# Start-up loads redistributed between the DMA queues, PE warm-up transposes, and a separate vector-engine epilogue for the final row tile

A Trainium2 kernel in raw Bass, reviewed for correctness before it was run.

## The reference

~~~python
import numpy as np
import jax
import jax.numpy as jnp
def _softmax(x, axis=-1):
    return jax.nn.softmax(x, axis=axis)
def _gelu(x):
    return jax.nn.gelu(x, approximate=True)
def _silu(x):
    return jax.nn.silu(x)
def _sigmoid(x):
    return jax.nn.sigmoid(x)
def _layernorm(x, axis=-1, eps=1e-05):
    m = jnp.mean(x, axis=axis, keepdims=True)
    v = jnp.var(x, axis=axis, keepdims=True)
    return (x - m) / jnp.sqrt(v + eps)
def _scatter_add(tgt, idx, src, axis=0):
    return tgt.at[idx].add(src)
def _segment_sum(src, seg, n):
    return jax.ops.segment_sum(src, seg, n)
kernel_name = 'mk_adj_resnorm_d1_adj_r2_4f5836'
def setup_inputs(seed: int=0):
    np.random.seed(seed)
    _w = jnp.asarray
    def _rec_inputs():
        import jax
        import jax.numpy as jnp
        _gk = jax.random.key(seed)
        x = -0.0005207 + 1.001 * jax.random.normal(jax.random.fold_in(_gk, 1), (4096, 128), jnp.float32)
        _a = jax.random.bernoulli(jax.random.fold_in(_gk, 2), 0.000976562, (4096, 4096))
        _a = jnp.logical_or(_a, jnp.swapaxes(_a, -1, -2))
        _a = jnp.logical_or(_a, jnp.eye(4096, dtype=bool))
        adj = _a.astype(jnp.int32)
        return (x, adj)
    x, adj = _rec_inputs()
    def _L0_gnn_setup():
        import math
        import jax, jax.numpy as jnp
        import numpy as np
        N = 4096
        F_IN = 128
        F_OUT = 128
        key = jax.random.key(seed)
        ks = jax.random.split(key, 9)
        s = 1.0 / math.sqrt(F_IN)
        return {'x': jax.random.normal(ks[0], (N, F_IN), dtype=jnp.float32), 'adj': jax.random.randint(ks[1], (N, N), 0, 2, dtype=jnp.int32), 'Wq': jax.random.uniform(ks[2], (F_OUT, F_IN), jnp.float32, -s, s), 'bq': jax.random.uniform(ks[3], (F_OUT,), jnp.float32, -s, s), 'Wk': jax.random.uniform(ks[4], (F_OUT, F_IN), jnp.float32, -s, s), 'bk': jax.random.uniform(ks[5], (F_OUT,), jnp.float32, -s, s), 'Wv': jax.random.uniform(ks[6], (F_OUT, F_IN), jnp.float32, -s, s), 'bv': jax.random.uniform(ks[7], (F_OUT,), jnp.float32, -s, s)}
    _L0_gnn_all = _L0_gnn_setup()
    _L0_gnn_in = {k: v for k, v in _L0_gnn_all.items() if k in ('Wq', 'bq', 'Wk', 'bk', 'Wv', 'bv')}
    del _L0_gnn_all
    return {'x': x, 'adj': adj, 'L0_gnn_Wq': _L0_gnn_in['Wq'], 'L0_gnn_bq': _L0_gnn_in['bq'], 'L0_gnn_Wk': _L0_gnn_in['Wk'], 'L0_gnn_bk': _L0_gnn_in['bk'], 'L0_gnn_Wv': _L0_gnn_in['Wv'], 'L0_gnn_bv': _L0_gnn_in['bv']}
def reference(x, adj, L0_gnn_Wq, L0_gnn_bq, L0_gnn_Wk, L0_gnn_bk, L0_gnn_Wv, L0_gnn_bv):
    import jax
    import jax.numpy as jnp
    def _L0_gnn_ref(x, adj, Wq, bq, Wk, bk, Wv, bv):
        import math
        import jax, jax.numpy as jnp
        import numpy as np
        N = 4096
        F_IN = 128
        F_OUT = 128
        q = x @ Wq.T + bq
        k = x @ Wk.T + bk
        v = x @ Wv.T + bv
        d = q.shape[-1]
        scores = q @ k.T / jnp.sqrt(jnp.asarray(d, q.dtype))
        neg = jnp.asarray(-9000000000000000.0, scores.dtype)
        scores = jnp.where(adj > 0, scores, neg)
        attention = jax.nn.softmax(scores, axis=-1)
        att = attention @ v
        return jax.nn.elu(att)
    x = _layernorm(x + _L0_gnn_ref(x, adj, L0_gnn_Wq, L0_gnn_bq, L0_gnn_Wk, L0_gnn_bk, L0_gnn_Wv, L0_gnn_bv), axis=-1)
    return x
_drawn_inputs = setup_inputs
def setup_inputs(seed=0):
    import zlib
    import numpy as np
    out = dict(_drawn_inputs(seed))
    spreads = {}
    factors = {'L0_gnn_bq': 8.0, 'L0_gnn_bk': 8.0}
    for name, (base, spread) in spreads.items():
        noise = np.random.default_rng([zlib.crc32(name.encode()), seed]).standard_normal(out[name].shape)
        drawn = base * np.exp(spread * noise) if base else spread * noise
        out[name] = jnp.asarray(drawn.astype(out[name].dtype))
    for name, factor in factors.items():
        out[name] = (out[name] * factor).astype(out[name].dtype)
    return out
~~~

## The kernel before

This version passed the check below.

~~~python
import math
from contextlib import ExitStack
import concourse.bass as bass
from concourse import mybir
ALU = mybir.AluOpType
ACT = mybir.ActivationFunctionType
AX_X = mybir.AxisListType.X
F32 = mybir.dt.float32
F16 = mybir.dt.float16
I32 = mybir.dt.int32
P = 128
STEPS = 8
BANK = 512
PIECE = 2 * BANK
MASKED = -9000000000000000.0
EPS = 1e-5
LOG_P_SCALE = 15.0 * math.log(2.0)
DMA_COLS = (PIECE, BANK,)
BY_DMA = len(DMA_COLS)
FIRST_PE = sum(DMA_COLS) // BANK
PE_GROUPS = STEPS - FIRST_PE
T_AT = {3: 4, 4: 6, 5: 7, 6: 8, 7: 10}
PV_ORDER = (3, 4, 5, 6, 0, 7, 1, 2)
POOL_OPS = 11
HAS_ATT, HAS_Y, HAS_MEAN = 2, 5, 6
def attention_kernel(nc, x, adj, wq, bq, wk, bk, wv, bv, out):
    N, D = x.shape
    TILES = N // P
    PIECES = N // PIECE
    BLOCKS = BANK // P
    SCALE = float(D) ** -0.5
    VW = 2 * D + 2
    assert D == P and N == STEPS * BANK and TILES % 2 == 0
    with ExitStack() as ctx:
        def sb(name, shape, dt):
            return ctx.enter_context(nc.sbuf_tensor(name, shape, dt))
        def psum(name, shape):
            return ctx.enter_context(nc.psum_tensor(name, shape, F32))
        def sem(name):
            return ctx.enter_context(nc.semaphore(name))
        ps_scores = [psum(f"ps_scores{n}", [P, PIECE]) for n in range(2)]
        ps_t = [psum(f"ps_t{n}", [P, BANK]) for n in range(2)]
        ps_out = [psum(f"ps_out{n}", [P, BANK]) for n in range(2)]
        x_rows = sb("x_rows", [P, TILES, D], F32)
        x_t = sb("x_t", [P, N], F32)
        w_rows = sb("w_rows", [P, 3, D], F32)
        w_t = sb("w_t", [P, 3, D], F32)
        b_cols = sb("b_cols", [P, 2], F32)
        bv_rows = sb("bv_rows", [P, D], F32)
        ident = sb("ident", [P, P], F32)
        q_hi = sb("q_hi", [P, N], F16)
        q_lo = sb("q_lo", [P, N], F16)
        k_hi = sb("k_hi", [P, N], F16)
        k_lo = sb("k_lo", [P, N], F16)
        v_parts = sb("v_parts", [P, TILES, VW], F16)
        v_sb = sb("v_sb", [P, 2, BLOCKS, D], F32)
        adj_sb = [sb(f"adj{n}", [P, N], I32) for n in range(2)]
        mask_sb = [a[:, :].bitcast(F32) for a in adj_sb]
        s_sb = [sb(f"scores{n}", [P, N], F32) for n in range(2)]
        max_parts = sb("max_parts", [P, 2, PIECES], F32)
        neg_max = sb("neg_max", [P, 2], F32)
        p_hi = sb("p_hi", [P, PE_GROUPS, BANK], F16)
        p_lo = sb("p_lo", [P, PE_GROUPS, BANK], F16)
        p_rows = [sb(f"p_rows{c}", [P, 2 * DMA_COLS[c]], F16) for c in range(BY_DMA)]
        p_turned = [[sb(f"p_turned{c}_{n}", [P, 2 * DMA_COLS[c] // P, P], F16) for n in range(2)] for c in range(BY_DMA)]
        max_raw = sb("max_raw", [P, 2], F32)
        recip = sb("recip", [P, 2], F32)
        att2 = sb("att2", [P, 2, 2 * D], F32)
        att_sum = sb("att_sum", [P, 2, D], F32)
        att = sb("att", [P, 2, D], F32)
        neg = sb("neg", [P, 2, D], F32)
        pos = sb("pos", [P, 2, D], F32)
        exp_neg = sb("exp_neg", [P, 2, D], F32)
        res = sb("res", [P, 2, D], F32)
        y = sb("y", [P, 2, D], F32)
        act_junk = sb("act_junk", [P, D], F32)
        y_sum = sb("y_sum", [P, 2], F32)
        neg_mean = sb("neg_mean", [P, 2], F32)
        sq_sum = sb("sq_sum", [P, 2], F32)
        var = sb("var", [P, 2], F32)
        rstd = sb("rstd", [P, 2], F32)
        stat_consts = sb("stat_consts", [P, 5], F32)
        expm1 = sb("expm1", [P, 2, D], F32)
        var_eps = sb("var_eps", [P, 2], F32)
        centred = sb("centred", [P, 2, D], F32)
        y_out = sb("y_out", [P, 2, D], F32)
        w_in = sem("w_in")
        b_in = sem("b_in")
        bv_in = sem("bv_in")
        x_in = [sem(f"x_in{n}") for n in range(4)]
        consts_set = sem("consts_set")
        ident_set = sem("ident_set")
        wt_ready = sem("wt_ready")
        wt_copied = sem("wt_copied")
        xt_ready = sem("xt_ready")
        xt_copied = sem("xt_copied")
        proj_ready = sem("proj_ready")
        proj_hi = sem("proj_hi")
        proj_lo = sem("proj_lo")
        v_ready = sem("v_ready")
        v_copied = sem("v_copied")
        v_lo = sem("v_lo")
        adj_in = [[sem(f"adj_in{n}_{c}") for c in range(PIECES)] for n in range(2)]
        mask_ready = sem("mask_ready")
        scores_ready = sem("scores_ready")
        masked_ready = sem("masked_ready")
        max_found = sem("max_found")
        max_ready = sem("max_ready")
        exp_done = sem("exp_done")
        pt_ready = sem("pt_ready")
        phi_ready = sem("phi_ready")
        plo_ready = sem("plo_ready")
        masking_begun = sem("masking_begun")
        turn_begun = sem("turn_begun")
        rows_hi = sem("rows_hi")
        rows_lo = sem("rows_lo")
        turned = [sem(f"turned{c}") for c in range(BY_DMA)]
        pv_done = sem("pv_done")
        recip_ready = sem("recip_ready")
        att_ready = sem("att_ready")
        relu_ready = sem("relu_ready")
        expneg_ready = sem("expneg_ready")
        ysum_ready = sem("ysum_ready")
        sqsum_ready = sem("sqsum_ready")
        pool_done = sem("pool_done")
        stored = [sem(f"stored{n}") for n in range(2)]
        x_tiled = x.rearrange("(t p) d -> p t d", p=P)
        adj_tiled = adj.rearrange("(t p) m -> t p m", p=P)
        out_tiled = out.rearrange("(t p) d -> t p d", p=P)
        XQ = TILES // 4
        def ps_xt(g):
            return ps_scores[g // 2 % 2][:, g % 2 * BANK:(g % 2 + 1) * BANK]
        ps_proj = ps_t + ps_out
        proj = [("q", 0, 3)] + [("k", g, g % 4) for g in range(STEPS)]
        AHEAD = len(proj)
        proj += [("q", g, g % 2) for g in range(1, STEPS)]
        def q_at(t):
            return [AHEAD + t - 4] if 0 <= t - 4 < STEPS - 1 else []
        def v_at(t):
            return [t - 1] if 0 <= t - 1 < STEPS else []
        def user_before(n):
            return max([m + 1 for m in range(n) if proj[m][2] == proj[n][2]], default=0)
        def last_user(bank):
            return 1 + max(n for n, p in enumerate(proj) if p[2] == bank)
        def ps_v(g):
            return ps_out[g % 2]
        def pv_count(i, g):
            return STEPS * i + PV_ORDER.index(g) + 1
        def exp_count(i, c):
            return PIECES * i + c + 1
        def bank_of(s, g):
            return (PE_GROUPS * s + g - FIRST_PE) % 2
        block = ctx.enter_context(nc.Block())
        @block.sync
        def _(sp):
            for n in range(4):
                if n == 1:
                    sp.dma_start(w_rows[:, 1, :], wk).then_inc(w_in, 16)
                    sp.dma_start(w_rows[:, 0, :], wq).then_inc(w_in, 16)
                    sp.dma_start(w_rows[:, 2, :], wv).then_inc(w_in, 16)
                sp.dma_start(x_rows[:, n * XQ:(n + 1) * XQ, :], x_tiled[:, n * XQ:(n + 1) * XQ, :]).then_inc(x_in[n], 16)
            def load_piece(i, slot, c, first):
                if not first:
                    sp.wait_ge(masked_ready, PIECES * (i - 2) + c + 1)
                cols = slice(c * PIECE, (c + 1) * PIECE)
                sp.dma_start(adj_sb[slot][:, cols], adj_tiled[i, :, cols]).then_inc(adj_in[slot][c], 16)
            def load(i, slot):
                for c in range(PIECES):
                    load_piece(i, slot, c, True)
            def store(i, slot):
                sp.wait_ge(pool_done, POOL_OPS * (i + 1))
                sp.dma_start(out_tiled[i], y_out[:, slot, :]).then_inc(stored[slot], 16)
            def turn(i, s, c):
                sp.wait_ge(rows_lo, BY_DMA * i + c + 1)
                sp.sem_inc(turn_begun, 1)
                sp.dma_start_transpose(p_turned[c][s][:, :, :], p_rows[c][:, :]).then_inc(turned[c], 16)
            def period(p, n, head=True, turns=True, stores=True, loads=True):
                if head:
                    load_piece(p + 1, 1 - n, 3, False)
                if stores:
                    store(p - 4, n)
                if loads:
                    load_piece(p + 2, n, 0, False)
                if loads:
                    load_piece(p + 2, n, 1, False)
                if turns:
                    turn(p - 1, 1 - n, 0)
                if loads:
                    load_piece(p + 2, n, 2, False)
                if turns:
                    turn(p - 1, 1 - n, 1)
            load(0, 0)
            load(1, 1)
            period(0, 0, head=False, turns=False, stores=False)
            period(1, 1, stores=False)
            period(2, 0, stores=False)
            period(3, 1, stores=False)
            with sp.Fori(2, TILES // 2 - 1) as pair:
                for n in range(2):
                    period(2 * pair + n, n)
            period(TILES - 2, 0, loads=False)
            period(TILES - 1, 1, head=False, loads=False)
            period(TILES, 0, head=False, loads=False)
            period(TILES + 1, 1, head=False, turns=False, loads=False)
            for i in range(TILES - 2, TILES):
                store(i, i % 2)
            for n in range(2):
                sp.wait_ge(stored[n], 16 * (TILES // 2))
        @block.gpsimd
        def _(pool):
            nc.gpsimd.memset(ident[:, :], 0.0).then_inc(consts_set, 1)
            for n, value in enumerate((-1.0 / D, 1.0 / D, EPS, -0.5, -1.0)):
                nc.gpsimd.memset(stat_consts[:, n:n + 1], value).then_inc(consts_set, 1)
            nc.gpsimd.memset(v_parts[:, :, 2 * D:VW], 1.0).then_inc(consts_set, 1)
            pool.wait_ge(consts_set, 7)
            nc.gpsimd.affine_select(out=ident[:, :], in_=ident[:, :], compare_op=ALU.not_equal, fill=1.0,
                                    base=0, pattern=[[-1, P]], channel_multiplier=1).then_inc(ident_set, 1)
            for g in range(STEPS):
                rows = slice(g * BLOCKS, (g + 1) * BLOCKS)
                pool.wait_ge(v_copied, 2 * g + 2)
                nc.gpsimd.tensor_tensor(v_parts[:, rows, 0:D], v_sb[:, g % 2], v_parts[:, rows, D:2 * D],
                                        ALU.subtract).then_inc(v_lo, 1)
            def low_rows(i, s, c):
                pool.wait_ge(rows_hi, BY_DMA * i + c + 1)
                w = DMA_COLS[c]
                nc.gpsimd.tensor_tensor(p_rows[c][:, w:], s_sb[s][:, c * PIECE:c * PIECE + w], p_rows[c][:, 0:w],
                                        ALU.subtract).then_inc(rows_lo, 1)
            def finish_y(i, s, first):
                base = POOL_OPS * i
                if not first:
                    pool.wait_ge(stored[s], 8 * (i - s))
                pool.wait_ge(att_ready, i + 1)
                nc.gpsimd.tensor_tensor(att_sum[:, s, :], att2[:, s, 0:D], att2[:, s, D:2 * D], ALU.add).then_inc(pool_done, 1)
                pool.wait_ge(pool_done, base + 1)
                nc.gpsimd.tensor_tensor(att[:, s, :], att_sum[:, s, :], bv_rows[:, :], ALU.add).then_inc(pool_done, 1)
                pool.wait_ge(relu_ready, 2 * i + 1)
                nc.gpsimd.tensor_tensor(res[:, s, :], pos[:, s, :], x_rows[:, bass.ds(i, 1), :], ALU.add).then_inc(pool_done, 1)
                pool.wait_ge(expneg_ready, i + 1)
                nc.gpsimd.tensor_tensor(expm1[:, s, :], exp_neg[:, s, :], stat_consts[:, 4:5].to_broadcast([P, D]),
                                        ALU.add).then_inc(pool_done, 1)
                pool.wait_ge(pool_done, base + 4)
                nc.gpsimd.tensor_tensor(y[:, s, :], res[:, s, :], expm1[:, s, :], ALU.add).then_inc(pool_done, 1)
            def finish_norm(i, s):
                one = slice(s, s + 1)
                base = POOL_OPS * i
                pool.wait_ge(ysum_ready, i + 1)
                nc.gpsimd.tensor_tensor(neg_mean[:, one], y_sum[:, one], stat_consts[:, 0:1], ALU.mult).then_inc(pool_done, 1)
                pool.wait_ge(pool_done, base + 6)
                nc.gpsimd.tensor_tensor(centred[:, s, :], y[:, s, :], neg_mean[:, one].to_broadcast([P, D]),
                                        ALU.add).then_inc(pool_done, 1)
                pool.wait_ge(sqsum_ready, i + 1)
                nc.gpsimd.tensor_tensor(var[:, one], sq_sum[:, one], stat_consts[:, 1:2], ALU.mult).then_inc(pool_done, 1)
                pool.wait_ge(pool_done, base + 8)
                nc.gpsimd.tensor_tensor(var_eps[:, one], var[:, one], stat_consts[:, 2:3], ALU.add).then_inc(pool_done, 1)
                pool.wait_ge(pool_done, base + 9)
                nc.gpsimd.tensor_tensor(rstd[:, one], var_eps[:, one], stat_consts[:, 3:4], ALU.pow).then_inc(pool_done, 1)
                pool.wait_ge(pool_done, base + 10)
                nc.gpsimd.tensor_tensor(y_out[:, s, :], centred[:, s, :], rstd[:, one].to_broadcast([P, D]),
                                        ALU.mult).then_inc(pool_done, 1)
            def period(p, n, has_rows=True, has_end=True, first=False):
                if has_end:
                    finish_y(p - 3, 1 - n, first)
                if has_rows:
                    low_rows(p - 1, 1 - n, 0)
                if has_end:
                    finish_norm(p - 3, 1 - n)
                if has_rows:
                    low_rows(p - 1, 1 - n, 1)
            period(1, 1, has_end=False)
            period(2, 0, has_end=False)
            pool.wait_ge(bv_in, 16)
            period(3, 1, first=True)
            period(4, 0, first=True)
            period(5, 1)
            with pool.Fori(3, TILES // 2) as pair:
                for n in range(2):
                    period(2 * pair + n, n)
            period(TILES, 0)
            period(TILES + 1, 1, has_rows=False)
            period(TILES + 2, 0, has_rows=False)
        @block.scalar
        def _(act):
            act.dma_start(b_cols[:, 0:1], bq.rearrange("(p a) -> p a", a=1)).then_inc(b_in, 16)
            act.dma_start(b_cols[:, 1:2], bk.rearrange("(p a) -> p a", a=1)).then_inc(b_in, 16)
            act.dma_start(bv_rows[:, :], bv.rearrange("(a d) -> a d", a=1).to_broadcast([P, D])).then_inc(bv_in, 16)
            def copy_x(g):
                act.wait_ge(xt_ready, g + 1)
                nc.scalar.activation(x_t[:, g * BANK:(g + 1) * BANK], ps_xt(g), ACT.Copy).then_inc(xt_copied, 1)
            def high_of_projection(n):
                which, g, bank = proj[n]
                cols = slice(g * BANK, (g + 1) * BANK)
                act.wait_ge(proj_ready, n + 1)
                if which == "k":
                    ins = nc.scalar.activation(k_hi[:, cols], ps_proj[bank][:, :], ACT.Identity, bias=b_cols[:, 1:2])
                else:
                    ins = nc.scalar.activation(q_hi[:, cols], ps_proj[bank][:, :], ACT.Identity, bias=b_cols[:, 0:1])
                ins.then_inc(proj_hi, 1)
            def copy_v(g):
                act.wait_ge(v_ready, g + 1)
                if g >= 2:
                    act.wait_ge(v_lo, g - 1)
                v = ps_v(g)[:, :].rearrange("p (b d) -> p b d", d=D)
                nc.scalar.activation(v_sb[:, g % 2], v, ACT.Copy).then_inc(v_copied, 1)
                nc.scalar.activation(v_parts[:, g * BLOCKS:(g + 1) * BLOCKS, D:2 * D], v, ACT.Copy).then_inc(v_copied, 1)
            copy_x(0)
            copy_x(1)
            act.wait_ge(wt_ready, 1)
            nc.scalar.activation(w_t[:, :, :], ps_t[0][:, 0:3 * D].rearrange("p (n d) -> p n d", d=D), ACT.Copy).then_inc(wt_copied, 1)
            act.wait_ge(b_in, 16 * 2)
            for g in range(2, STEPS + 2):
                if g < STEPS:
                    copy_x(g)
                if g == 2:
                    high_of_projection(0)
                high_of_projection(g - 1)
            def exp_piece(i, s, c):
                if c == 0:
                    act.wait_ge(max_ready, i + 1)
                cols = slice(c * PIECE, (c + 1) * PIECE)
                nc.scalar.activation(s_sb[s][:, cols], s_sb[s][:, cols], ACT.Exp,
                                     bias=neg_max[:, s:s + 1]).then_inc(exp_done, 1)
            def high_part(i, s, g, first):
                k = g - FIRST_PE
                act.wait_ge(pt_ready, PE_GROUPS * i + k + 1)
                if not first:
                    act.wait_ge(pv_done, pv_count(i - 1, g))
                nc.scalar.activation(p_hi[:, k, :], ps_t[bank_of(s, g)][:, :], ACT.Copy).then_inc(phi_ready, 1)
            def high_rows(i, s, c, first):
                w = DMA_COLS[c]
                act.wait_ge(exp_done, exp_count(i, c))
                if not first:
                    act.wait_ge(turned[c], 16 * i)
                nc.scalar.activation(p_rows[c][:, 0:w], s_sb[s][:, c * PIECE:c * PIECE + w], ACT.Copy).then_inc(rows_hi, 1)
            def attention(i, s):
                act.wait_ge(recip_ready, i + 1)
                nc.scalar.activation(att2[:, s, :], ps_out[s][:, 0:2 * D], ACT.Copy, scale=recip[:, s:s + 1]).then_inc(att_ready, 1)
            def elu_exp(i, s):
                act.wait_ge(pool_done, POOL_OPS * i + HAS_ATT)
                nc.scalar.activation(pos[:, s, :], att[:, s, :], ACT.Relu).then_inc(relu_ready, 1)
                nc.scalar.activation(neg[:, s, :], att[:, s, :], ACT.Relu, scale=-1.0).then_inc(relu_ready, 1)
                act.wait_ge(relu_ready, 2 * i + 2)
                nc.scalar.activation(exp_neg[:, s, :], neg[:, s, :], ACT.Exp, scale=-1.0).then_inc(expneg_ready, 1)
            def row_sum(i, s):
                act.wait_ge(pool_done, POOL_OPS * i + HAS_Y)
                nc.scalar.activation(act_junk[:, :], y[:, s, :], ACT.Copy, accum_out=y_sum[:, s:s + 1]).then_inc(ysum_ready, 1)
            def square_sum(i, s):
                act.wait_ge(pool_done, POOL_OPS * i + HAS_MEAN)
                nc.scalar.activation(act_junk[:, :], y[:, s, :], ACT.Square, bias=neg_mean[:, s:s + 1],
                                     accum_out=sq_sum[:, s:s + 1]).then_inc(sqsum_ready, 1)
            def period(p, n, has_1=True, has_2=True, has_3=True, warm=True):
                for j in range(STEPS):
                    if not warm:
                        for g in v_at(STEPS * p + j):
                            copy_v(g)
                        for m in q_at(STEPS * p + j):
                            high_of_projection(m)
                    if j == 0 and has_3:
                        attention(p - 3, 1 - n)
                    for g in range(FIRST_PE, STEPS):
                        if T_AT[g] + 1 == j + STEPS and has_2:
                            high_part(p - 2, n, g, not warm and p == 2)
                        if T_AT[g] + 1 == j and has_1:
                            high_part(p - 1, 1 - n, g, not warm and p == 1)
                    if j == 2 and has_1:
                        high_rows(p - 1, 1 - n, 0, not warm and p == 1)
                    if j == 4 and has_1:
                        high_rows(p - 1, 1 - n, 1, not warm and p == 1)
                    if j % 2 == 1 and has_1:
                        exp_piece(p - 1, 1 - n, j // 2)
                    if j == 2 and has_3:
                        elu_exp(p - 3, 1 - n)
                    if j == 4 and has_3:
                        row_sum(p - 3, 1 - n)
                    if j == 6 and has_3:
                        square_sum(p - 3, 1 - n)
            period(0, 0, has_1=False, has_2=False, has_3=False, warm=False)
            period(1, 1, has_2=False, has_3=False, warm=False)
            period(2, 0, has_3=False, warm=False)
            period(3, 1)
            with act.Fori(2, TILES // 2) as pair:
                for n in range(2):
                    period(2 * pair + n, n)
            period(TILES, 0)
            period(TILES + 1, 1, has_1=False)
            period(TILES + 2, 0, has_1=False, has_2=False)
        @block.vector
        def _(dve):
            def low_of_projection(n):
                which, g, bank = proj[n]
                cols = slice(g * BANK, (g + 1) * BANK)
                dve.wait_ge(proj_hi, n + 1)
                if which == "k":
                    ins = nc.vector.scalar_tensor_tensor(out=k_lo[:, cols], in0=ps_proj[bank][:, :], scalar=b_cols[:, 1:2],
                                                         in1=k_hi[:, cols], op0=ALU.add, op1=ALU.subtract)
                else:
                    ins = nc.vector.scalar_tensor_tensor(out=q_lo[:, cols], in0=ps_proj[bank][:, :], scalar=b_cols[:, 0:1],
                                                         in1=q_hi[:, cols], op0=ALU.add, op1=ALU.subtract)
                ins.then_inc(proj_lo, 1)
            def mask_piece(i, s, c):
                cols = slice(c * PIECE, (c + 1) * PIECE)
                dve.wait_ge(adj_in[s][c], 8 * (i - s) + 16)
                nc.vector.tensor_scalar(mask_sb[s][:, cols], adj_sb[s][:, cols], 0.0, MASKED / SCALE,
                                        ALU.is_le, ALU.mult).then_inc(mask_ready, 1)
            def masked_piece(i, s, c, first):
                cols = slice(c * PIECE, (c + 1) * PIECE)
                if not first:
                    if c < BY_DMA:
                        dve.wait_ge(rows_lo, BY_DMA * (i - 2) + c + 1)
                    if 2 * c + 1 >= FIRST_PE:
                        dve.wait_ge(pt_ready, PE_GROUPS * (i - 2) + 2 * c + 2 - FIRST_PE)
                dve.wait_ge(mask_ready, PIECES * i + c + 1)
                dve.wait_ge(scores_ready, PIECES * i + c + 1)
                dve.sem_inc(masking_begun, 1)
                nc.vector.tensor_tensor_reduce(out=s_sb[s][:, cols], in0=ps_scores[c % 2][:, :], in1=mask_sb[s][:, cols],
                                               scale=SCALE, scalar=-3.0e38, op0=ALU.add, op1=ALU.max,
                                               accum_out=max_parts[:, s, c:c + 1]).then_inc(masked_ready, 1)
            def row_max(i, s):
                dve.wait_ge(masked_ready, PIECES * (i + 1))
                nc.vector.tensor_reduce(max_raw[:, s:s + 1], max_parts[:, s, :], AX_X, ALU.max,
                                        negate=True).then_inc(max_found, 1)
                dve.wait_ge(max_found, i + 1)
                nc.vector.tensor_scalar(neg_max[:, s:s + 1], max_raw[:, s:s + 1], LOG_P_SCALE, None,
                                        ALU.add).then_inc(max_ready, 1)
            def low_part(i, s, g):
                k = g - FIRST_PE
                dve.wait_ge(phi_ready, PE_GROUPS * i + k + 1)
                nc.vector.tensor_tensor(p_lo[:, k, :], ps_t[bank_of(s, g)][:, :], p_hi[:, k, :],
                                        ALU.subtract).then_inc(plo_ready, 1)
            def reciprocal(i, s):
                dve.wait_ge(pv_done, STEPS * (i + 1))
                nc.vector.reciprocal(recip[:, s:s + 1], ps_out[s][:, 2 * D:2 * D + 1]).then_inc(recip_ready, 1)
            def period(p, n, has_scores=True, has_1=True, has_2=True, warm=True, makes_mask=True):
                for j in range(STEPS):
                    if not warm:
                        for m in q_at(STEPS * p + j):
                            low_of_projection(m)
                    for g in range(FIRST_PE, STEPS):
                        if T_AT[g] + 1 == j + STEPS and has_2:
                            low_part(p - 2, n, g)
                        if T_AT[g] + 1 == j and has_1:
                            low_part(p - 1, 1 - n, g)
                    if j == 7 and has_2:
                        reciprocal(p - 2, n)
                    if j % 2 == 1 and has_scores:
                        masked_piece(p, n, j // 2, not warm and p < 2)
                        if makes_mask:
                            mask_piece(p + 1, 1 - n, j // 2)
                    if j == 7 and has_scores:
                        row_max(p, n)
            for n in range(AHEAD):
                low_of_projection(n)
                if n >= AHEAD - PIECES:
                    mask_piece(0, 0, n - AHEAD + PIECES)
            period(0, 0, has_1=False, has_2=False, warm=False)
            period(1, 1, has_2=False, warm=False)
            with dve.Fori(1, TILES // 2 - 1) as pair:
                for n in range(2):
                    period(2 * pair + n, n)
            period(TILES - 2, 0)
            period(TILES - 1, 1, makes_mask=False)
            period(TILES, 0, has_scores=False)
            period(TILES + 1, 1, has_scores=False, has_1=False)
        @block.tensor
        def _(pe):
            def project(n):
                which, g, bank = proj[n]
                if user_before(n):
                    pe.wait_ge(proj_lo, user_before(n))
                nc.tensor.matmul(ps_proj[bank][:, :], w_t[:, "qk".index(which), :], x_t[:, g * BANK:(g + 1) * BANK],
                                 start=True, stop=True).then_inc(proj_ready, 1)
            def project_v(g):
                if g < 2:
                    pe.wait_ge(proj_lo, last_user(2 + g))
                else:
                    pe.wait_ge(v_copied, 2 * g - 2)
                for b in range(BLOCKS):
                    t = g * BLOCKS + b
                    last = nc.tensor.matmul(ps_v(g)[:, b * D:(b + 1) * D], x_t[:, t * P:(t + 1) * P], w_t[:, 2, :],
                                            start=True, stop=True)
                last.then_inc(v_ready, 1)
            def transpose_x(g):
                if g % 2 == 0:
                    pe.wait_ge(x_in[g // 2], 16)
                if g >= 4:
                    pe.wait_ge(xt_copied, g - 3)
                for b in range(BLOCKS):
                    last = nc.tensor.transpose(ps_xt(g)[:, b * P:(b + 1) * P], x_rows[:, g * BLOCKS + b, :], ident[:, :])
                last.then_inc(xt_ready, 1)
            pe.wait_ge(ident_set, 1)
            transpose_x(0)
            transpose_x(1)
            pe.wait_ge(w_in, 16 * 3)
            for n in range(3):
                last = nc.tensor.transpose(ps_t[0][:, n * D:(n + 1) * D], w_rows[:, n, :], ident[:, :])
            last.then_inc(wt_ready, 1)
            for g in range(2, STEPS + 2):
                if g < STEPS:
                    transpose_x(g)
                if g == 2:
                    pe.wait_ge(wt_copied, 1)
                    pe.wait_ge(xt_copied, 1)
                    project(0)
                pe.wait_ge(xt_copied, g - 1)
                project(g - 1)
            def scores(i, j, first):
                c = j // 2
                place = ps_scores[c % 2][:, j % 2 * BANK:(j % 2 + 1) * BANK]
                cols = slice(j * BANK, (j + 1) * BANK)
                rows = bass.ds(i * P, P)
                if j % 2 == 0 and not (first and c < 2):
                    pe.wait_ge(masked_ready, PIECES * i + c - 1)
                if first:
                    pe.wait_ge(proj_lo, j + 2)
                nc.tensor.matmul(place, q_hi[:, rows], k_hi[:, cols], start=True, stop=False)
                nc.tensor.matmul(place, q_hi[:, rows], k_lo[:, cols], start=False, stop=False)
                last = nc.tensor.matmul(place, q_lo[:, rows], k_hi[:, cols], start=False, stop=True)
                if j % 2 == 1:
                    last.then_inc(scores_ready, 1)
            def transposes(i, s, g, first):
                k = g - FIRST_PE
                bank = bank_of(s, g)
                pe.wait_ge(exp_done, exp_count(i, g // 2))
                if first and k < 2:
                    pe.wait_ge(proj_lo, last_user(bank))
                else:
                    pe.wait_ge(plo_ready, PE_GROUPS * i + k - 1)
                for b in range(BLOCKS):
                    kb = g * BLOCKS + b
                    last = nc.tensor.transpose(ps_t[bank][:, b * P:(b + 1) * P], s_sb[s][:, kb * P:(kb + 1) * P], ident[:, :])
                last.then_inc(pt_ready, 1)
            def values(i, s, g, first):
                if g >= FIRST_PE:
                    pe.wait_ge(plo_ready, PE_GROUPS * i + g - FIRST_PE + 1)
                elif g % 2 == 0 or pv_count(0, g - 1) > pv_count(0, g):
                    pe.wait_ge(turned[g // 2], 16 * i + 16)
                if g == PV_ORDER[0] and not first:
                    pe.wait_ge(att_ready, i - 1)
                if first:
                    pe.wait_ge(v_copied, 2 * STEPS)
                    pe.wait_ge(v_lo, STEPS)
                for b in range(BLOCKS):
                    k = g * BLOCKS + b
                    if g >= FIRST_PE:
                        high = p_hi[:, g - FIRST_PE, b * P:(b + 1) * P]
                        low = p_lo[:, g - FIRST_PE, b * P:(b + 1) * P]
                    else:
                        high = p_turned[g // 2][s][:, g % 2 * BLOCKS + b, :]
                        low = p_turned[g // 2][s][:, DMA_COLS[g // 2] // P + g % 2 * BLOCKS + b, :]
                    nc.tensor.matmul(ps_out[s][:, 0:2 * D + 1], high, v_parts[:, k, 0:2 * D + 1],
                                     start=(g == PV_ORDER[0] and b == 0), stop=False)
                    last = nc.tensor.matmul(ps_out[s][:, D:2 * D + 1], low, v_parts[:, k, D:2 * D + 1],
                                            start=False, stop=(g == PV_ORDER[-1] and b == BLOCKS - 1))
                last.then_inc(pv_done, 1)
            def period(p, n, has_scores=True, has_1=True, has_2=True, warm=True):
                for j in range(STEPS):
                    if has_scores:
                        scores(p, j, not warm and p == 0)
                    if not warm:
                        for g in v_at(STEPS * p + j):
                            project_v(g)
                        for m in q_at(STEPS * p + j):
                            project(m)
                    for g in range(FIRST_PE, STEPS):
                        if T_AT[g] == j + STEPS and has_2:
                            transposes(p - 2, n, g, False)
                        if T_AT[g] == j and has_1:
                            transposes(p - 1, 1 - n, g, not warm)
                    if j < 7 and has_2:
                        values(p - 2, n, PV_ORDER[j + 1], False)
                    if j == 7 and has_1:
                        values(p - 1, 1 - n, PV_ORDER[0], not warm)
            period(0, 0, has_1=False, has_2=False, warm=False)
            period(1, 1, has_2=False, warm=False)
            pe.wait_ge(proj_lo, len(proj))
            pe.wait_ge(v_lo, STEPS)
            period(2, 0)
            period(3, 1)
            with pe.Fori(2, TILES // 2) as pair:
                for n in range(2):
                    period(2 * pair + n, n)
            period(TILES, 0, has_scores=False)
            period(TILES + 1, 1, has_scores=False, has_1=False)
_INS = ["x", "adj", "L0_gnn_Wq", "L0_gnn_bq", "L0_gnn_Wk", "L0_gnn_bk", "L0_gnn_Wv", "L0_gnn_bv"]
def kernel(**inputs):
    import numpy as _np
    import concourse.bacc as _bacc
    from concourse.bass_utils import run_bass_kernel_spmd as _run
    nc = _bacc.Bacc("TRN2", target_bir_lowering=False, num_devices=1)
    arrays, args = {}, []
    for name in _INS:
        a = _np.ascontiguousarray(inputs[name])
        arrays[f"in_{name}_dram"] = a
        args.append(nc.dram_tensor(f"in_{name}_dram", a.shape, mybir.dt.from_np(a.dtype), kind="ExternalInput").ap())
    out = nc.dram_tensor("out_0_dram", inputs["x"].shape, F32, kind="ExternalOutput").ap()
    attention_kernel(nc, *args, out)
    r = _run(nc, [arrays], core_ids=[0])
    return r.results[0]["out_0_dram"]
~~~

## The change

The change shortens both ends of the kernel. At the start, x arrives in five chunks with two small ones first, the weights move to the Activation queue, the biases move to the SP queue, and nine throwaway transposes keep TensorE busy while data arrives. At the end, the last row tile no longer passes through the Pool/ACT epilogue. `finish_last` does it mostly on VectorE with fused operations and `bn_stats`/`bn_aggr`, using ACT only for the exponential and Pool only for the power.

~~~diff
--- before.py
+++ after.py
@@ -21,8 +21,11 @@
 PE_GROUPS = STEPS - FIRST_PE
 T_AT = {3: 4, 4: 6, 5: 7, 6: 8, 7: 10}
 PV_ORDER = (3, 4, 5, 6, 0, 7, 1, 2)
 POOL_OPS = 11
+LAST_OPS = 10
+WARM_UP = 9
+X_CHUNKS = ((0, 1), (1, 2), (2, 4), (4, 6), (6, 8))
 HAS_ATT, HAS_Y, HAS_MEAN = 2, 5, 6
 def attention_kernel(nc, x, adj, wq, bq, wk, bk, wv, bv, out):
     N, D = x.shape
     TILES = N // P
@@ -83,12 +86,14 @@
         expm1 = sb("expm1", [P, 2, D], F32)
         var_eps = sb("var_eps", [P, 2], F32)
         centred = sb("centred", [P, 2, D], F32)
         y_out = sb("y_out", [P, 2, D], F32)
+        moment_parts = sb("moment_parts", [P, 6], F32)
+        moments = sb("moments", [P, 2], F32)
         w_in = sem("w_in")
         b_in = sem("b_in")
         bv_in = sem("bv_in")
-        x_in = [sem(f"x_in{n}") for n in range(4)]
+        x_in = [sem(f"x_in{n}") for n in range(len(X_CHUNKS))]
         consts_set = sem("consts_set")
         ident_set = sem("ident_set")
         wt_ready = sem("wt_ready")
         wt_copied = sem("wt_copied")
@@ -122,13 +127,15 @@
         expneg_ready = sem("expneg_ready")
         ysum_ready = sem("ysum_ready")
         sqsum_ready = sem("sqsum_ready")
         pool_done = sem("pool_done")
+        last_done = sem("last_done")
+        last_exp = sem("last_exp")
+        last_rstd = sem("last_rstd")
         stored = [sem(f"stored{n}") for n in range(2)]
         x_tiled = x.rearrange("(t p) d -> p t d", p=P)
         adj_tiled = adj.rearrange("(t p) m -> t p m", p=P)
         out_tiled = out.rearrange("(t p) d -> t p d", p=P)
-        XQ = TILES // 4
         def ps_xt(g):
             return ps_scores[g // 2 % 2][:, g % 2 * BANK:(g % 2 + 1) * BANK]
         ps_proj = ps_t + ps_out
         proj = [("q", 0, 3)] + [("k", g, g % 4) for g in range(STEPS)]
@@ -152,14 +159,15 @@
             return (PE_GROUPS * s + g - FIRST_PE) % 2
         block = ctx.enter_context(nc.Block())
         @block.sync
         def _(sp):
-            for n in range(4):
+            for n, (begin, end) in enumerate(X_CHUNKS):
+                tiles = slice(begin * BLOCKS, end * BLOCKS)
+                sp.dma_start(x_rows[:, tiles, :], x_tiled[:, tiles, :]).then_inc(x_in[n], 16)
                 if n == 1:
-                    sp.dma_start(w_rows[:, 1, :], wk).then_inc(w_in, 16)
-                    sp.dma_start(w_rows[:, 0, :], wq).then_inc(w_in, 16)
-                    sp.dma_start(w_rows[:, 2, :], wv).then_inc(w_in, 16)
-                sp.dma_start(x_rows[:, n * XQ:(n + 1) * XQ, :], x_tiled[:, n * XQ:(n + 1) * XQ, :]).then_inc(x_in[n], 16)
+                    sp.dma_start(b_cols[:, 0:1], bq.rearrange("(p a) -> p a", a=1)).then_inc(b_in, 16)
+                    sp.dma_start(b_cols[:, 1:2], bk.rearrange("(p a) -> p a", a=1)).then_inc(b_in, 16)
+            sp.dma_start(bv_rows[:, :], bv.rearrange("(a d) -> a d", a=1).to_broadcast([P, D])).then_inc(bv_in, 16)
             def load_piece(i, slot, c, first):
                 if not first:
                     sp.wait_ge(masked_ready, PIECES * (i - 2) + c + 1)
                 cols = slice(c * PIECE, (c + 1) * PIECE)
@@ -201,10 +209,11 @@
             period(TILES - 2, 0, loads=False)
             period(TILES - 1, 1, head=False, loads=False)
             period(TILES, 0, head=False, loads=False)
             period(TILES + 1, 1, head=False, turns=False, loads=False)
-            for i in range(TILES - 2, TILES):
-                store(i, i % 2)
+            store(TILES - 2, 0)
+            sp.wait_ge(last_done, LAST_OPS)
+            sp.dma_start(out_tiled[TILES - 1], y_out[:, 1, :]).then_inc(stored[1], 16)
             for n in range(2):
                 sp.wait_ge(stored[n], 16 * (TILES // 2))
         @block.gpsimd
         def _(pool):
@@ -276,14 +285,15 @@
                 for n in range(2):
                     period(2 * pair + n, n)
             period(TILES, 0)
             period(TILES + 1, 1, has_rows=False)
-            period(TILES + 2, 0, has_rows=False)
+            pool.wait_ge(last_done, 9)
+            nc.gpsimd.tensor_tensor(rstd[:, 1:2], var_eps[:, 1:2], stat_consts[:, 3:4], ALU.pow).then_inc(last_rstd, 1)
         @block.scalar
         def _(act):
-            act.dma_start(b_cols[:, 0:1], bq.rearrange("(p a) -> p a", a=1)).then_inc(b_in, 16)
-            act.dma_start(b_cols[:, 1:2], bk.rearrange("(p a) -> p a", a=1)).then_inc(b_in, 16)
-            act.dma_start(bv_rows[:, :], bv.rearrange("(a d) -> a d", a=1).to_broadcast([P, D])).then_inc(bv_in, 16)
+            act.dma_start(w_rows[:, 1, :], wk).then_inc(w_in, 16)
+            act.dma_start(w_rows[:, 0, :], wq).then_inc(w_in, 16)
+            act.dma_start(w_rows[:, 2, :], wv).then_inc(w_in, 16)
             def copy_x(g):
                 act.wait_ge(xt_ready, g + 1)
                 nc.scalar.activation(x_t[:, g * BANK:(g + 1) * BANK], ps_xt(g), ACT.Copy).then_inc(xt_copied, 1)
             def high_of_projection(n):
@@ -381,9 +391,10 @@
                 for n in range(2):
                     period(2 * pair + n, n)
             period(TILES, 0)
             period(TILES + 1, 1, has_1=False)
-            period(TILES + 2, 0, has_1=False, has_2=False)
+            act.wait_ge(last_done, 4)
+            nc.scalar.activation(exp_neg[:, 1, :], neg[:, 1, :], ACT.Exp).then_inc(last_exp, 1)
         @block.vector
         def _(dve):
             def low_of_projection(n):
                 which, g, bank = proj[n]
@@ -428,9 +439,38 @@
                                         ALU.subtract).then_inc(plo_ready, 1)
             def reciprocal(i, s):
                 dve.wait_ge(pv_done, STEPS * (i + 1))
                 nc.vector.reciprocal(recip[:, s:s + 1], ps_out[s][:, 2 * D:2 * D + 1]).then_inc(recip_ready, 1)
-            def period(p, n, has_scores=True, has_1=True, has_2=True, warm=True, makes_mask=True):
+            def finish_last(i, s):
+                one = slice(s, s + 1)
+                dve.wait_ge(pv_done, STEPS * (i + 1))
+                nc.vector.reciprocal(recip[:, one], ps_out[s][:, 2 * D:2 * D + 1]).then_inc(last_done, 1)
+                dve.wait_ge(last_done, 1)
+                dve.wait_ge(bv_in, 16)
+                nc.vector.scalar_tensor_tensor(out=att_sum[:, s, :], in0=ps_out[s][:, 0:D], scalar=recip[:, one],
+                                               in1=bv_rows[:, :], op0=ALU.mult, op1=ALU.add).then_inc(last_done, 1)
+                dve.wait_ge(last_done, 2)
+                nc.vector.scalar_tensor_tensor(out=att[:, s, :], in0=ps_out[s][:, D:2 * D], scalar=recip[:, one],
+                                               in1=att_sum[:, s, :], op0=ALU.mult, op1=ALU.add).then_inc(last_done, 1)
+                dve.wait_ge(last_done, 3)
+                nc.vector.tensor_scalar(neg[:, s, :], att[:, s, :], 0.0, None, ALU.min).then_inc(last_done, 1)
+                nc.vector.scalar_tensor_tensor(out=res[:, s, :], in0=att[:, s, :], scalar=0.0, in1=x_rows[:, i, :],
+                                               op0=ALU.max, op1=ALU.add).then_inc(last_done, 1)
+                dve.wait_ge(last_exp, 1)
+                dve.wait_ge(last_done, 5)
+                nc.vector.scalar_tensor_tensor(out=y[:, s, :], in0=exp_neg[:, s, :], scalar=-1.0, in1=res[:, s, :],
+                                               op0=ALU.add, op1=ALU.add).then_inc(last_done, 1)
+                dve.wait_ge(last_done, 6)
+                nc.vector.bn_stats(moment_parts[:, :], y[:, s, :]).then_inc(last_done, 1)
+                dve.wait_ge(last_done, 7)
+                nc.vector.bn_aggr(moments[:, :], moment_parts[:, :]).then_inc(last_done, 1)
+                dve.wait_ge(last_done, 8)
+                nc.vector.tensor_scalar(var_eps[:, one], moments[:, 1:2], EPS, None, ALU.add).then_inc(last_done, 1)
+                dve.wait_ge(last_rstd, 1)
+                dve.wait_ge(stored[s], 16 * (i // 2))
+                nc.vector.tensor_scalar(y_out[:, s, :], y[:, s, :], moments[:, 0:1], rstd[:, one],
+                                        ALU.subtract, ALU.mult).then_inc(last_done, 1)
+            def period(p, n, has_scores=True, has_1=True, has_2=True, warm=True, makes_mask=True, last=False):
                 for j in range(STEPS):
                     if not warm:
                         for m in q_at(STEPS * p + j):
                             low_of_projection(m)
@@ -438,9 +478,9 @@
                         if T_AT[g] + 1 == j + STEPS and has_2:
                             low_part(p - 2, n, g)
                         if T_AT[g] + 1 == j and has_1:
                             low_part(p - 1, 1 - n, g)
-                    if j == 7 and has_2:
+                    if j == 7 and has_2 and not last:
                         reciprocal(p - 2, n)
                     if j % 2 == 1 and has_scores:
                         masked_piece(p, n, j // 2, not warm and p < 2)
                         if makes_mask:
@@ -458,9 +498,10 @@
                     period(2 * pair + n, n)
             period(TILES - 2, 0)
             period(TILES - 1, 1, makes_mask=False)
             period(TILES, 0, has_scores=False)
-            period(TILES + 1, 1, has_scores=False, has_1=False)
+            period(TILES + 1, 1, has_scores=False, has_1=False, last=True)
+            finish_last(TILES - 1, 1)
         @block.tensor
         def _(pe):
             def project(n):
                 which, g, bank = proj[n]
@@ -478,16 +519,19 @@
                     last = nc.tensor.matmul(ps_v(g)[:, b * D:(b + 1) * D], x_t[:, t * P:(t + 1) * P], w_t[:, 2, :],
                                             start=True, stop=True)
                 last.then_inc(v_ready, 1)
             def transpose_x(g):
-                if g % 2 == 0:
-                    pe.wait_ge(x_in[g // 2], 16)
+                for n, (begin, end) in enumerate(X_CHUNKS):
+                    if g == begin:
+                        pe.wait_ge(x_in[n], 16)
                 if g >= 4:
                     pe.wait_ge(xt_copied, g - 3)
                 for b in range(BLOCKS):
                     last = nc.tensor.transpose(ps_xt(g)[:, b * P:(b + 1) * P], x_rows[:, g * BLOCKS + b, :], ident[:, :])
                 last.then_inc(xt_ready, 1)
             pe.wait_ge(ident_set, 1)
+            for n in range(WARM_UP):
+                nc.tensor.transpose(ps_t[1][:, n % BLOCKS * P:(n % BLOCKS + 1) * P], ident[:, :], ident[:, :])
             transpose_x(0)
             transpose_x(1)
             pe.wait_ge(w_in, 16 * 3)
             for n in range(3):
~~~

## The check

The check is the build for the chip, then a run in the instruction-level simulator with its race detector on. The run must end, and the outputs must be finite and agree with the reference within bounds. The ways it can end:

A. it passes
B. a data race: two accesses to the same memory (SBUF, PSUM or DRAM) that nothing orders, a PSUM bank conflict among them
C. a semaphore race: a wait that different increments can meet, or an increment or clear that is not ordered with a wait and can change what the wait sees
D. deadlock or hang: instructions wait on each other for ever, whether the build finds the cycle, the simulator stops, or the run times out
E. NaN or inf turns up in an output or on the way
F. wrong values: finite, but they differ from the reference by more than the check allows
G. a read of memory that was never written or still holds another tile's data, or an access out of bounds
H. the build refuses the kernel: no space, an operand or instruction that the hardware rules do not allow, or a check of the builder such as low-precision accumulation
I. the chip stops the program with an error

## The review, before the run

**Riskiest area: slot-1 buffers that VectorE now writes.** `att_sum`, `att`, `neg`, `res`, `y`, `var_eps` and `y_out` were last used by tile 29 on Pool and ACT. `finish_last(31, 1)` itself starts only on `pv_done >= 256`, so older readers must be ordered by other paths.

- VectorE has already run `low_part(31, 1, 7)`, which waits for `phi_ready >= 160`. ACT issues that increment in period 33 at j=3.
- Before it, at j=2 of the same period, ACT runs `elu_exp(30)`, which waits for `pool_done >= 332`. Tile 29 ends at 330, so all its Pool operations have finished, including the `centred` read of `y` and the reads of `var_eps`, `att_sum` and `res`.
- ACT's tile-29 reads of `att`, `neg` and `y` are covered too. Pool waited on `expneg_ready` and `sqsum_ready` before its own later increments.
- `recip[:, 1:2]`: `attention(29)` reads it. PE waits for `att_ready >= 30` before the first group of tile 31, and `pv_done` carries that to VectorE.
- `exp_neg[:, 1]`: Pool's tile-29 read precedes ACT's `row_sum(29)` wait, so ACT may overwrite it.
- `rstd[:, 1:2]`: tile 29's use and the last write are both on Pool, and `last_done >= 9` separates them.
- `y_out[:, 1]`: `dve.wait_ge(stored[s], 16 * (i // 2))` is 240, which is the fifteen stores of tiles 1 to 29. Store 31 is issued only after `last_done >= 10`, so it cannot help meet that wait.

**Counts in `finish_last`.**
- The increments are reciprocal 1, `att_sum` 2, `att` 3, `neg` 4, `res` 5, `y` 6, `bn_stats` 7, `bn_aggr` 8, `var_eps` 9, `y_out` 10. `LAST_OPS = 10` matches.
- ACT waits for 4, Pool for 9, SP for 10. Only VectorE increments this semaphore, in order.
- Operations 4 and 5 run back to back with ACT waiting on the first. The old kernel did the same with `relu_ready`.
- Every read-after-write on VectorE is covered by a wait.

**Removed periods.**
- `recip_ready` now ends at 31, and its last waiter, `attention(30)`, needs 31.
- `pool_done` ends at 341, and `store(30)` needs 341.
- `stored[0]` and `stored[1]` both still reach 256.
- Nothing waits for an `att_ready`, `relu_ready` or `sqsum_ready` value that tile 31 would have supplied.
- The chain VectorE, ACT exponential, VectorE, Pool power, VectorE, SP store has no cycle.

**Start-up.**
- Each chunk has its own semaphore, and `transpose_x` waits at g = 0, 1, 2, 4, 6. That covers groups 0 to 7.
- `w_in` still totals 48 and `b_in` 32, and their waiters are unchanged.
- VectorE reads `b_cols` only after `proj_hi`, which follows ACT's `b_in` wait.
- `bv_in` is waited on by both Pool and VectorE.

**Warm-up.** The transposes read `ident` after `ident_set` and write `ps_t[1]`, a whole bank that no engine reads yet. Its next writer is `project(2)` (k, group 1, bank 1) on the same engine with `start=True`. The PSUM page of the Trainium skill says TensorE writes land in issue order. The first reader waits on `proj_ready`, so stale data, bits and bank conflicts are closed.

**PSUM at the end.** VectorE reads `ps_out[1]` after PE's last increment. ACT's `attention(30)` reads `ps_out[0]`, another bank. Each fused operation has one PSUM tensor input and an SBUF scalar.

**Numerics.**
- `ps_out[:, 0:D]` holds the low-v product and `[D:2D]` the high one. Both are scaled by `recip`, with `bv` added once.
- ELU is `max(att,0) + exp(min(att,0)) - 1`. Since `neg` is now non-positive, dropping `scale=-1.0` is right.
- `bn_stats` writes six values for 128 elements. `bn_aggr` gives mean and population variance, as `jnp.var` does.
- EPS is added before the power of -0.5. The final operation is `(y - mean) * rstd`.

**Space.** SBUF use is about 193 KiB per partition plus 32 bytes, under the roughly 208 KiB usable. Semaphores number about 56.

**Least trusted place.** The `bn_stats`/`bn_aggr` pair and the immediate-scalar `scalar_tensor_tensor` forms are new to this file. Their shapes look legal, but no earlier line in it exercises them.

A 90%, B 3%, C 1%, D 1%, E 0.5%, F 2%, G 0.5%, H 2%, I 0%.

Forecast: A

## The result

The version passed the check. It also gave the right result on a Trainium2 chip.

## Which parts matter

Each of these was run through the same check:

- the change without its part at lines 130 to 206 (from `XQ = TILES // 4`) of the kernel before: failed with a data race ("RaceCondition: Single-core race (core 0) / WRITE(w_rows) without proper synchronization with prior op WRITE(w_rows) that updates w_in to 16, but this WRITE only waited on w_in >= 0. Both are SDMA packets (numbered per (queue, engine) ring, over the whole run, in the order their producers registered them): prior is packets on HWDGE queue of Activation (qActDynamicHW) engines 0,1,2,3,4,5,6,7,8,9,10,11,12,13,14,15 (#0 on engine 0); current is packets on HWDGE queue of SP (qSPDynamicHW) engines 0,1,2,3,4,5,6,7,8,9,10,11,12,13,14,15 (#1 on engine 0): differen")
- the change without its part at lines 280 to 385 (from `period(TILES + 2, 0, has_rows=False)`) of the kernel before: failed with a data race ("RaceCondition: Single-core race (core 0) / WRITE(b_cols) without proper synchronization with prior op WRITE(b_cols) that updates b_in to 16, but this WRITE only waited on b_in >= 0. Both are SDMA packets (numbered per (queue, engine) ring, over the whole run, in the order their producers registered them): prior is packets on HWDGE queue of Activation (qActDynamicHW) engines 0,1,2,3,4,5,6,7,8,9,10,11,12,13,14,15 (#0 on engine 0); current is packets on HWDGE queue of SP (qSPDynamicHW) engines 0,1,2,3,4,5,6,7,8,9,10,11,12,13,14,15 (#2 on engine 0): differen")

## Why

The version passed the check and gave the right result on a Trainium2 chip. Two places carry most of the risk.

**Start-up loads.** No wait orders the two queues' loads, so each weight and bias must be loaded on one of them and not on both.
- In the full change, SP no longer loads the weights. ACT does, with `act.dma_start(w_rows[:, 1, :], wk).then_inc(w_in, 16)` and two more, so `w_in` totals 48, which matches `pe.wait_ge(w_in, 16 * 3)`.
- The biases go the other way. SP now adds 32 to `b_in`, and ACT still waits for `16 * 2`.
- The runs with a part left out decide this place. With the old SP part kept, both queues wrote `w_rows`, and the run failed with a race on `WRITE(w_rows)`. SP's packet #1 is `wk`, after the first x load.
- With the old ACT and Pool part kept, both queues wrote `b_cols`, and the run failed on `WRITE(b_cols)`. SP's packet #2 is `bq`, after two x chunks.
- Each load moved is therefore a removal on one queue and an addition on the other, and an addition without the removal is a race. A removal without the addition would leave the semaphore short of its wait; each half-version also had such a gap (`b_in` with the old SP part, `w_in` with the old ACT part), which was not reached. The later effects of those half-versions were not reached.
- The x chunks and the PE waits read the same table, `X_CHUNKS`. The waits fall at g = 0, 1, 2, 4 and 6, each on its own semaphore.

**Slot-1 buffers in the final tile.** `finish_last(31, 1)` writes buffers that Pool and ACT used for tile 29.
- Before it, VectorE runs `low_part(31, 1, 7)`, which waits for `phi_ready >= 160`. ACT issues that increment after `elu_exp(30)` has waited for `pool_done >= 332`. Tile 29 ends at 330.
- `recip[:, 1:2]` is freed by `pe.wait_ge(att_ready, i - 1)`, which is 30 for tile 31. It reaches VectorE through `pv_done >= 256`.
- `y_out[:, 1, :]` may still be read by the store of tile 29. `dve.wait_ge(stored[s], 16 * (i // 2))` asks for 240, which is the fifteen stores of tiles 1 to 29. Without that line, nothing after the store orders VectorE behind it (not run).

**The chain itself.** `last_done` rises from 1 to 10 on VectorE alone.
- ACT waits for 4, which is `neg`. Pool waits for 9, which is `var_eps`. SP waits for 10, which is `y_out`.
- A Pool wait of 8 would let the power read `var_eps` before its write (not run).
- Dependent VectorE steps wait on each other by value, for example `dve.wait_ge(last_done, 6)` before `bn_stats`.

**Removed periods.** Dropping the last Pool and ACT periods starves no one. `recip_ready` ends at 31 and `attention(30)` needs 31. `pool_done` ends at 341 and `store(30)` needs 341. SP's final store now waits on `last_done`; left on `pool_done`, it would need 352 and wait for ever (no run reached this).

**Numerics.** The two `scalar_tensor_tensor` steps add the low and high products and count `bv` once. `neg` is now `min(att, 0)`, so the exponential takes no `scale=-1.0`. Keeping the old scale would give values of one or more on the negative side (not run). The pass shows that `bn_aggr` delivers mean and variance in the order the code reads them.

**Warm-up.** The nine transposes write `ps_t[1]`, and the next writer is `project(2)` on the same engine with `start=True`. No reader comes before it.

**Not settled.** No run removes a wait inside `finish_last`, the warm-up, or the chunk table alone. These parts rest on the trace of the code and on the full version passing. No time was shown, so whether either end became shorter is open.

## On a chip

A simulator pass alone would leave the chip's own timing and data open, but this version also gave the right result on a Trainium2 chip. The gain from the warm-up stays open: the Trainium skill's page "TensorE: Matmul & The Clock Gate" says that PE transposes do not count as busy in the same way, and no timing is shown.

## The review in hindsight

The review forecast a pass, and it passed. The deciding step was to treat the slot-1 buffers as the risk and not to take `pv_done >= 256` as cover for all of them: "`finish_last(31, 1)` itself starts only on `pv_done >= 256`, so older readers must be ordered by other paths." It then followed the path through `phi_ready >= 160` and `pool_done >= 332` back to tile 29's end at 330, and closed `recip`, `exp_neg`, `rstd` and `y_out` separately.

At start-up it checked "`w_in` still totals 48 and `b_in` 32". That count would also have exposed both half-versions that were run. With the old SP part, weight loads on both queues would total 96 on `w_in`. With the old ACT part, bias loads on both would total 64 on `b_in`. The review did not say in words that each buffer has a single loading queue, but the totals fit it.

Its least trusted place, the `bn_stats`/`bn_aggr` pair and the new operand forms, gave no trouble in the check or on the chip. No flaw that bears on the outcome shows in the steps. The line that each fused operation has a PSUM input and an SBUF scalar holds for the two that read `ps_out`; the other two take an immediate scalar and read SBUF.

## What to carry to other kernels

When a load moves to another DMA queue, check that the old queue has lost it and that the semaphore's total still equals the largest wait. Both half-moved versions run here failed at once with a write-write race between the SP and Activation queues. When one iteration gets its own epilogue on another engine, list every buffer it reuses and find the wait that orders the last reader and the last writer on the old engine, a store's DMA included. Put each dependent VectorE step behind a wait that covers its producer, or behind an explicit drain, because the Trainium skill's page "VectorE: DVE Perf Modes" reports stale same-engine reads with no semaphore between two consecutive operations.
